# A change to a kernel

A Trainium2 kernel in Tile for eight cores. Each change is traced through the code before it is run; then its result is given, and at the end why.

## The inputs

From the reference program:

~~~python
kernel_name = 'mk_decoder_postln_d1_seqx_r4_31ab53'
~~~

The reference program's inputs, by name, type and shape, before any split over the cores:

~~~text
x: bfloat16 [4, 512, 512]
ctx_2048: bfloat16 [4, 512, 512]
L0_attn_ln_g: bfloat16 [512]
L0_attn_ln_b: bfloat16 [512]
L0_attn_Wq: bfloat16 [512, 512]
L0_attn_bq: bfloat16 [512]
L0_attn_Wk: bfloat16 [512, 512]
L0_attn_bk: bfloat16 [512]
L0_attn_Wv: bfloat16 [512, 512]
L0_attn_bv: bfloat16 [512]
L0_attn_Wo: bfloat16 [512, 512]
L0_attn_bo: bfloat16 [512]
L0_ffn_router_weight: bfloat16 [512, 64]
L0_ffn_gate_proj: bfloat16 [64, 512, 192]
L0_ffn_up_proj: bfloat16 [64, 512, 192]
L0_ffn_down_proj: bfloat16 [64, 192, 512]
~~~

## The kernel

This version passes the check below. Parts that the changes do not touch are left out, as marked.

~~~python
import numpy as np
import concourse.bass as bass
import concourse.tile as tile
from concourse import mybir
BF = mybir.dt.bfloat16
F16 = mybir.dt.float16
F32 = mybir.dt.float32
I32 = mybir.dt.int32
U32 = mybir.dt.uint32
ALU = mybir.AluOpType
AF = mybir.ActivationFunctionType
AX = mybir.AxisListType.X
GROUPS = [list(range(8))]
NEG = -1.0e9
SCALE = 1.0 / float(np.sqrt(32.0))
def input_shard_spec():
    b = ("core_a", "core_b")
    e = ("core_a", "core_b", "hbm")
    return {
        "x": (b, None, None),
        "ctx_2048": (b, None, None),
        "L0_ffn_gate_proj": (e, None, None),
        "L0_ffn_up_proj": (e, None, None),
        "L0_ffn_down_proj": (e, None, None),
    }
def _consts():
# ... lines 27 to 32 left out
    iotas = np.tile(np.repeat(np.arange(16.0), 8), 16)[None, :].repeat(128, 0)
# ... lines 34 to 44 left out
    trash = np.tile(2049.0 + p[:, None] + 128.0 * np.arange(2)[None, :], (1, 8))
    return cb.astype(np.float32), ch.astype(np.float32), trash.astype(np.float32)
def kernel(tc, ins, outs):
    nc = tc.nc
# ... lines 49 to 54 left out
    for c in range(8):
        aux[c, 1, :, 0:128] = NEG if c % 2 == 0 else 0.0
        aux[c, 2, :, 128:256] = 0.0 if c % 2 == 0 else NEG
    import ml_dtypes
    cb_d = nc.inline_tensor(cb_np, name="cst_b")
# ... lines 60 to 63 left out
    with contextlib.ExitStack() as es:
        W = es.enter_context(tc.sbuf_pool(name="w", bufs=1))
        wk = es.enter_context(tc.sbuf_pool(name="wk", bufs=2))
        es_at = contextlib.ExitStack()
        AT = es_at.enter_context(tc.sbuf_pool(name="at", bufs=1))
        ps = es.enter_context(tc.psum_pool(name="ps", bufs=1))
        def pa(name, shape=(128, 512), dt=F32):
            return ps.tile(list(shape), dt, tag="a", bufs=3, name=name)
        def pb(name):
            return ps.tile([128, 1024], F32, tag="b", bufs=2, name=name)
        om = ps.tile([128, 512], F32, tag="o", bufs=1, name="om")
        EV = mybir.EngineType
        es_m = contextlib.ExitStack()
# ... lines 77 to 79 left out
        wu = W.tile([128, 512], BF, name="wu")
        nc.vector.memset(wu[:], 0.0)
        half = W.tile([128, 4], F32, name="half")
# ... lines 83 to 87 left out
        xk = AT.tile([128, 4, 512], BF, name="xk")
        for i in range(4):
            xd = nc.sync.dma_start(out=xk[:, i, :], in_=ins["x"][0, bass.ds(blk[i], 128), :])
        id32 = W.tile([128, 128], F32, name="id32")
        nc.scalar.dma_start(out=id32[:], in_=cb_d[:, 0:128])
        gb = W.tile([128, 2, 4], BF, name="gb")
        nc.scalar.dma_start(out=gb[:, 0, :], in_=ins["L0_attn_ln_g"][:].rearrange("(p k) -> p k", k=4))
        nc.scalar.dma_start(out=gb[:, 1, :], in_=ins["L0_attn_ln_b"][:].rearrange("(p k) -> p k", k=4))
        def wload(name, eng, pat="(p k) n -> p k n"):
            t = AT.tile([128, 4, 512], BF, tag=name, name=name)
            kw = {"k": 4} if "(p k)" in pat else {"m": 4}
            eng.dma_start(out=t[:], in_=ins[name][:, :].rearrange(pat, **kw))
            return t
        st1 = AT.tile([128, 16, 768], BF, name="st1")
        st2 = AT.tile([128, 16, 768], BF, name="st2")
# ... lines 103 to 105 left out
        cb = W.tile([128, 512], BF, name="cb")
# ... lines 107 to 111 left out
        brow = AT.tile([12, 128], BF, name="brow")
        for i, n in enumerate(("bq", "bk", "bv")):
            nc.sync.dma_start(out=brow[4 * i:4 * i + 4, :], in_=ins["L0_attn_" + n][:].rearrange("(m p) -> m p", m=4))
        ctx = AT.tile([128, 4, 512], BF, name="ctx")
# ... lines 116 to 118 left out
        gbf = W.tile([128, 2, 4], F32, name="gbf")
        vh = AT.tile([128, 4, 16, 33], BF, name="vh")
        vl = AT.tile([128, 4, 16, 33], BF, name="vl")
        v2 = AT.tile([128, 4, 16, 33], BF, name="v2")
        pg = nc.dram_tensor("pg", [2304, 512], BF)
        xg = nc.dram_tensor("xg", [2048, 512], BF)
        def warm(n):
            for _ in range(n):
                nc.tensor.matmul(om[:, 392:512], wu[:, 0:128], wu[:, 0:120], start=True, stop=True)
        def ln_rs(mv):
            rs = wk.tile([128, 1], F32, tag="rs", bufs=8, name="rs")
            nc.gpsimd.tensor_scalar_add(rs[:], mv[:, 1:2], 1e-5)
            nc.gpsimd.tensor_tensor(rs[:], rs[:], half[:, 0:1], ALU.pow)
            return rs
        def ln_stats(y):
            st = wk.tile([128, 6], F32, tag="st", bufs=4, name="st")
            nc.vector.bn_stats(st[:], y)
            mv = wk.tile([128, 2], F32, tag="mv", bufs=8, name="mv")
            nc.vector.bn_aggr(mv[:], st[:])
            return mv, ln_rs(mv)
        def ln_apply(dst, y, mv, rs):
            nc.vector.tensor_scalar(dst, y, mv[:, 0:1], rs[:, 0:1], ALU.subtract, ALU.mult)
        warm(70)
        xn = AT.tile([128, 4, 512], F32, tag="A", name="xn")
        mv4 = wk.tile([128, 4, 2], F32, bufs=1, name="mv4")
        rs4 = wk.tile([128, 4], F32, bufs=1, name="rs4")
        nb4 = wk.tile([128, 4], F32, bufs=1, name="nb4")
        def stats4(i):
            st = wk.tile([128, 6], F32, tag="st", bufs=4, name="st")
            nc.vector.bn_stats(st[:], xk[:, i, :])
            nc.vector.bn_aggr(mv4[:, i, :], st[:])
        def rs_nb(i, n):
            r = rs4[:, i:i + n]
            nc.gpsimd.tensor_scalar_add(r, mv4[:, i:i + n, 1], 1e-5)
            nc.gpsimd.tensor_tensor(r, r, half[:, 0:n], ALU.pow)
        def nb_xn(i, n):
            nc.vector.scalar_tensor_tensor(nb4[:, i:i + n], mv4[:, i:i + n, 0], -1.0, rs4[:, i:i + n], ALU.mult, ALU.mult)
            for j in range(i, i + n):
                nc.scalar.activation(out=xn[:, j, :], in_=xk[:, j, :], func=AF.Identity, scale=rs4[:, j:j + 1], bias=nb4[:, j:j + 1])
# ... lines 158 to 168 left out
        xh = AT.tile([128, 4, 512], BF, tag="B", name="xh")
        xl = AT.tile([128, 4, 512], BF, tag="C", name="xl")
        for k in range(4):
# ... lines 172 to 176 left out
            if k:
                warm(2)
            nc.scalar.activation(out=xh[:, k, :], in_=tp[:], func=AF.Identity, scale=gbf[:, 0, k:k + 1])
            nc.vector.scalar_tensor_tensor(xl[:, k, :], tp[:], gbf[:, 0, k:k + 1], xh[:, k, :], ALU.mult, ALU.subtract)
        bps = pa("bps", [128, 12], BF)
        nc.tensor.transpose(bps[:], brow[:], ident[0:12, 0:12])
        bcol = W.tile([128, 12], F32, name="bcol")
        nc.vector.tensor_copy(bcol[:], bps[:])
        cbp = om[:, 0:12]
        def bias(i, w_):
            for m in range(4):
                for k in range(4):
                    nc.tensor.matmul(cbp[:, 4 * i + m:4 * i + m + 1], w_[:, k, 128 * m:128 * (m + 1)], gb[:, 1, k:k + 1], start=(k == 0), stop=(k == 3))
        bias(0, wq)
        bias(1, wkk)
        nc.vector.tensor_tensor(bcol[:, 0:8], bcol[:, 0:8], cbp[:, 0:8], ALU.add)
        wo = wload("L0_attn_Wo", nc.scalar, "(m p) n -> p m n")
        borow = AT.tile([1, 512], BF, name="borow")
        nc.scalar.dma_start(out=borow[:], in_=ins["L0_attn_bo"][:].rearrange("(o n) -> o n", o=1))
        wr = W.tile([128, 4, 64], BF, name="wr")
# ... lines 197 to 203 left out
        dn = [AT.tile([128, 4, 768], BF, tag=f"D{i}", name=f"dn{i}") for i in range(3)]
        def own(t, k):
            return t[:, k, :].rearrange("p (a o t) -> p a o t", a=2, o=2)[:, :, 0, :]
        st1v = st1[:].rearrange("p (m r) t -> p m r t", r=4)
        for mp in range(2):
            ms = slice(2 * mp, 2 * mp + 2)
            for m in (2 * mp, 2 * mp + 1):
                kp = pb("kp")
                cols = slice(128 * m, 128 * (m + 1))
                for k in range(4):
                    nc.tensor.matmul(kp[:, 0:512], wkk[:, k, cols], xh[:, k, :], start=(k == 0), stop=False)
                    nc.tensor.matmul(kp[:, 0:512], wkk[:, k, cols], xl[:, k, :], start=False, stop=(k == 3))
                for k in range(4):
                    qo = kp[:, 512:768].rearrange("p (a t) -> p a t", a=2)
                    nc.tensor.matmul(qo, wq[:, k, cols], own(xh, k), start=(k == 0), stop=False)
                    nc.tensor.matmul(qo, wq[:, k, cols], own(xl, k), start=False, stop=(k == 3))
                nc.scalar.activation(out=dn[0][:, m, 256:768], in_=kp[:, 0:512], func=AF.Identity, bias=bcol[:, 4 + m:5 + m])
                nc.vector.scalar_tensor_tensor(dn[1][:, m, 256:768], kp[:, 0:512], bcol[:, 4 + m:5 + m], dn[0][:, m, 256:768], ALU.add, ALU.subtract)
                nc.gpsimd.tensor_copy(dn[2][:, m, 256:768], dn[0][:, m, 256:768])
                nc.scalar.activation(out=dn[0][:, m, 0:256], in_=kp[:, 512:768], func=AF.Identity, bias=bcol[:, m:m + 1])
                nc.vector.scalar_tensor_tensor(dn[2][:, m, 0:256], kp[:, 512:768], bcol[:, m:m + 1], dn[0][:, m, 0:256], ALU.add, ALU.subtract)
                nc.gpsimd.tensor_copy(dn[1][:, m, 0:256], dn[0][:, m, 0:256])
            for b3 in range(3):
                for r in range(4):
                    eng = (nc.scalar if mp == 0 else nc.sync, nc.gpsimd, nc.sync)[b3]
                    eng.dma_start(out=st1v[32 * b3:32 * b3 + 32, ms, r, :], in_=dn[b3][32 * r:32 * r + 32, ms, :])
        cT = AT.tile([128, 4, 512], BF, tag="A", name="cT")
        st2v = st2[:].rearrange("p (m r) t -> p m r t", r=4)
        def ctxt(m):
            tp = pa("tpc", [128, 512], BF)
            for i in range(4):
                nc.tensor.transpose(tp[:, 128 * i:128 * (i + 1)], ctx[:, i, 128 * m:128 * (m + 1)], ident)
            nc.scalar.copy(cT[:, m, :], tp[:])
            if m == 3:
                for r in range(4):
                    for row in (0, 32):
                        nc.gpsimd.dma_start(out=st2v[row:row + 32, :, r, 256:768], in_=cT[32 * r:32 * r + 32, :, :])
        vps = {}
        def vproj(i, half_):
            if half_ == 0:
                vps[i] = pa("vp")
            vp = vps[i]
            for k in (0, 1) if half_ == 0 else (2, 3):
                nc.tensor.matmul(vp[:], xh[:, k, 128 * i:128 * (i + 1)], wv[:, k, :], start=(k == 0), stop=False)
                nc.tensor.matmul(vp[:], xl[:, k, 128 * i:128 * (i + 1)], wv[:, k, :], start=False, stop=(k == 3))
            if half_ == 1:
                vp3 = vp[:].rearrange("p (h d) -> p h d", h=16)
                nc.scalar.copy(vh[:, i, :, 0:32], vp3)
                nc.vector.tensor_tensor(vl[:, i, :, 0:32], vp3, vh[:, i, :, 0:32], ALU.subtract)
        def vbias():
            bias(2, wv)
            nc.vector.tensor_tensor(bcol[:, 8:12], bcol[:, 8:12], cbp[:, 8:12], ALU.add)
            for m in range(4):
                nc.vector.tensor_copy(bvr[:, 0, m, :], bcol[:, 8 + m:9 + m].to_broadcast([128, 128]))
                nc.vector.tensor_scalar(bvr[:, 1, m, :], bvr[:, 0, m, :], -1.0, bcol[:, 8 + m:9 + m], ALU.mult, ALU.add)
        nc.gpsimd.memset(v2[:, :, :, 32:33], 1.0)
        for i in range(4):
            nc.gpsimd.tensor_copy(v2[:, i, :, 0:32], ctx[:, i, :].rearrange("p (h d) -> p h d", h=16))
        gw = W.tile([128, 8, 4, 192], BF, name="gw")
        uw = W.tile([128, 8, 4, 192], BF, name="uw")
        d0 = W.tile([128, 8, 512], BF, name="d0")
        d1 = W.tile([128, 8, 512], BF, name="d1")
        gu1 = W.tile([128, 8, 4, 128], BF, name="gu1")
        ch = W.tile([128, 2336], F16, name="ch")
        trash = W.tile([128, 16], F32, name="trash")
        nc.gpsimd.dma_start(out=ch[:], in_=ch_d[:, :])
        nc.gpsimd.dma_start(out=trash[:], in_=tr_d[:, :])
        bvr = AT.tile([128, 2, 4, 128], BF, name="bvr")
        def g_load(q):
            e2 = slice(2 * q, 2 * q + 2)
            nc.sync.dma_start(out=gw[:, e2], in_=ins["L0_ffn_gate_proj"][e2, :, :].rearrange("e (p k) n -> p e k n", k=4))
            nc.gpsimd.tensor_copy(gu1[:, e2, :, 0:64], gw[:, e2, :, 128:192])
        def u_load(q):
            e2 = slice(2 * q, 2 * q + 2)
            nc.sync.dma_start(out=uw[:, e2], in_=ins["L0_ffn_up_proj"][e2, :, :].rearrange("e (p k) n -> p e k n", k=4))
            nc.gpsimd.tensor_copy(gu1[:, e2, :, 64:128], uw[:, e2, :, 128:192])
        def d_load(q):
            e4 = slice(4 * q, 4 * q + 4)
            nc.sync.dma_start(out=d0[:, e4], in_=ins["L0_ffn_down_proj"][e4, 0:128, :].rearrange("e p n -> p e n"))
            nc.sync.dma_start(out=d1[0:64, e4], in_=ins["L0_ffn_down_proj"][e4, 128:192, :].rearrange("e p n -> p e n"))
        def z_load(a, n):
            nc.sync.dma_start(out=pg[128 * a:128 * (a + n), :].rearrange("(a p) d -> p a d", p=128), in_=wu[:].unsqueeze(1).to_broadcast([128, n, 512]))
# ... lines 286 to 295 left out
        class Attention:
            def __init__(self, sx, r0, vs, post):
                self.sx, self.r0, self.vs, self.post = sx, r0, vs, post
                self.nm, self.P = {}, {}
            def q(self, hd, a):
                return self.sx[:, hd, 128 * a:128 * a + 128]
            def k(self, hd, lo, hi):
                return self.sx[:, hd, 256 + lo:256 + hi]
            def p1(self, a, u):
                g, c = u // 4, u % 4
                if c == 0:
                    self.nm[a, g] = wk.tile([128, 8 if a == 0 else 4], BF, tag=f"nm{a}", bufs=3, name="nm")
                xa = pa("s1")
                if a == 0:
                    for j in range(2):
                        hd = 2 * u + j
                        nc.tensor.matmul(xa[:, 256 * j:256 * j + 256], self.q(hd, 0), self.k(hd, 0, 256), start=True, stop=True)
                        nc.tensor.matmul(xa[:, 256 * j:256 * j + 128], ident, tri, start=False, stop=True, skip_group_check=True)
                    nc.vector.reduce_max(self.nm[a, g][:, 2 * c:2 * c + 2], xa[:].rearrange("p (j k) -> p j k", j=2), axis=AX, negate=True)
                else:
                    nc.tensor.matmul(xa[:], self.q(u, 1), self.k(u, 0, 512), start=True, stop=True)
                    nc.tensor.matmul(xa[:, 256:384], ident, tri, start=False, stop=True, skip_group_check=True)
                    nc.vector.reduce_max(self.nm[a, g][:, c:c + 1], xa[:], axis=AX, negate=True)
            def row(self, a, g):
                n = 8 if a == 0 else 4
                mt = om[0:n, 264:392]
                nc.tensor.matmul(mt, self.nm[a, g][:], ident, start=True, stop=True)
                mts = wk.tile([8, 128], BF, tag="mts", bufs=3, name="mts")
                nc.vector.tensor_copy(mts[0:n, :], mt)
                rd = nc.sync.dma_start(out=self.sx[self.r0:self.r0 + 1, n * g:n * g + n, 128 * a:128 * a + 128], in_=mts[0:n, :])
                with tc.issue_after(rd.ins):
                    paced.pop(0)()
            def s2(self, a, u):
                tt = pb("s2")
                nk = 2 if a == 0 else 4
                for j in range(8 // nk):
                    hd = 8 // nk * u + j
                    for kb in range(nk):
                        c0 = 128 * (nk * j + kb)
                        nc.tensor.matmul(tt[:, c0:c0 + 128], self.k(hd, 128 * kb, 128 * kb + 128), self.q(hd, a), start=True, stop=True)
                        if kb == 2 * a:
                            nc.tensor.matmul(tt[:, c0:c0 + 128], tri, ident, start=False, stop=True, skip_group_check=True)
                t = AT.tile([128, 1024], F16, tag="pT", bufs=5, name="pT")
                nc.scalar.activation(out=t[:], in_=tt[:], func=AF.Exp, scale=SCALE)
                self.P[a, u] = t
            def av(self, a, g):
                n, nk = (8, 2) if a == 0 else (4, 4)
                o0 = 0 if a == 0 else 132 * (g % 2)
                o = om[:, o0:o0 + 33 * n].rearrange("p (i d) -> p i d", i=n)
                for i in range(n):
                    src = self.P[a, 2 * g + 2 * i // n]
                    i2 = i % (n // 2)
                    c, tot = 0, nk * len(self.vs)
                    for kb in range(nk):
                        c0 = 128 * (nk * i2 + kb)
                        for v_ in self.vs:
                            nc.tensor.matmul(o[:, i, :], src[:, c0:c0 + 128], v_[:, kb, n * g + i, :], start=(c == 0), stop=(c == tot - 1))
                            c += 1
                rc = wk.tile([128, 8, 1], F32, tag="rc", bufs=2, name="rc")
                nc.vector.reciprocal(rc[:, 0:n], o[:, :, 32:33])
                aof = wk.tile([128, 256], F32, tag="aof", bufs=2, name="aof")
                nc.vector.tensor_tensor(aof[:, 0:32 * n].rearrange("p (i d) -> p i d", i=n), o[:, :, 0:32], rc[:, 0:n].to_broadcast([128, n, 32]), ALU.mult)
                self.post(a, g, aof[:, 0:32 * n])
        aoT = AT.tile([128, 4, 2, 2, 128], BF, tag="B", name="aoT")
        hls = {}
        def post1(a, g, aof):
            w_ = 256 if a == 0 else 128
            hl = wk.tile([128, 2, 256], BF, tag="hl", bufs=4, name="hl")
            nc.scalar.copy(hl[:, 0, 0:w_], aof)
            nc.vector.tensor_tensor(hl[:, 1, 0:w_], aof, hl[:, 0, 0:w_], ALU.subtract)
            for m in range(w_ // 128):
                hls[a, w_ // 128 * g + m] = hl[:, :, 128 * m:128 * m + 128]
        xr = AT.tile([128, 2, 512], F32, tag="L0_attn_Wk", name="xr")
        xrp = AT.tile([128, 2, 2, 512], BF, tag="L0_attn_Wq", name="xrp")
        def resid():
            cps = pa("cps")
            for m in range(4):
                for f in range(2):
                    nc.tensor.matmul(cps[:], bvr[:, f, m, :], wo[:, m, :], start=(m == 0 and f == 0), stop=False)
            nc.tensor.matmul(cps[:], cb[0:1, 384:512], borow[:], start=False, stop=True)
            for a in range(2):
                nc.vector.tensor_tensor(xr[:, a, :], cps[:], xk[:, 2 * a, :], ALU.add)
                nc.gpsimd.tensor_copy(xrp[:, a, 0, :], xr[:, a, :])
                nc.gpsimd.tensor_tensor(xrp[:, a, 1, :], xr[:, a, :], xrp[:, a, 0, :], ALU.subtract)
        yps = {}
        def aot(a, ms):
            tp = pa("tpo", [128, 4, 2, 128], BF)
            for i, m in enumerate(ms):
                for f in range(2):
                    nc.tensor.transpose(tp[:, i, f, :], hls[a, m][:, f, :], ident)
            nc.scalar.copy(aoT[:, ms[0]:ms[-1] + 1, a], tp[:, 0:len(ms)])
        def wom(a, ms):
            if 0 in ms:
                yps[a] = pa("yp")
                for f in range(2):
                    nc.tensor.matmul(yps[a][:], ident, xrp[:, a, f, :], start=(f == 0), stop=False)
            for m in ms:
                for f in range(2):
                    nc.tensor.matmul(yps[a][:], aoT[:, m, a, f, :], wo[:, m, :], start=False, stop=(m == 3 and f == 1))
        x1 = AT.tile([128, 2, 512], F32, tag="A", name="x1")
        x1hls = AT.tile([128, 2, 16, 64], BF, tag="D0", name="x1hls")
        def ln1(a):
            yp = yps[a]
            mv, rs = ln_stats(yp[:])
            nb = wk.tile([128, 1], F32, tag="nb", bufs=4, name="nb")
            nc.vector.scalar_tensor_tensor(nb[:], mv[:, 0:1], -1.0, rs[:], ALU.mult, ALU.mult)
            v = lambda t: t.rearrange("p (h d) -> p h d", h=16)
            nc.scalar.activation(out=x1hls[:, a, :, 0:32], in_=v(yp[:]), func=AF.Identity, scale=rs[:, 0:1], bias=nb[:, 0:1])
            ln_apply(x1[:, a, :], yp[:], mv, rs)
            nc.vector.tensor_tensor(x1hls[:, a, :, 32:64], v(x1[:, a, :]), x1hls[:, a, :, 0:32], ALU.subtract)
        def x1t(a):
            for g in range(2):
                tq = pa("tpq", [64, 8, 128], BF)
                for i in range(8):
                    nc.tensor.transpose(tq[:, i, :], x1hls[:, a, 8 * g + i, :], ident)
                (nc.scalar.copy if g == 0 else nc.vector.tensor_copy)(st2[0:64, 8 * g:8 * g + 8, 128 * a:128 * a + 128], tq[:])
        y2 = AT.tile([128, 2, 512], F32, tag="L0_attn_Wv", name="y2")
        ysts = wk.tile([128, 2, 4, 6], F32, bufs=1, name="ysts")
        def post2(a, g, aof):
            w_ = 256 if a == 0 else 128
            cols = slice(w_ * g, w_ * g + w_)
            (nc.vector if a == 1 and g == 3 else nc.gpsimd).tensor_tensor(y2[:, a, cols], aof, x1[:, a, cols], ALU.add)
            nc.vector.bn_stats(ysts[:, a, g, :], y2[:, a, cols])
        x2f = W.tile([128, 2, 512], F32, name="x2f")
        x2 = W.tile([128, 2, 512], BF, name="x2")
        x2T = AT.tile([128, 4, 256], F32, tag="C", name="x2T")
        wr32 = W.tile([128, 4, 64], F32, name="wr32")
        nc.gpsimd.tensor_copy(wr32[:], wr[:])
        wt = W.tile([128, 8, 2, 8], BF, name="wt")
        m8 = W.tile([128, 2, 8], F32, name="m8")
        nm = W.tile([128, 2], F32, name="nmr")
        sm = W.tile([128, 2], F32, name="sm")
        ex = W.tile([128, 2, 64], F32, name="ex")
        em = W.tile([128, 2, 64], F32, name="em")
        def ln2(a):
            mv = wk.tile([128, 2], F32, tag="mv", bufs=8, name="mv")
            nc.vector.bn_aggr(mv[:], ysts[:, a, 0:2 + 2 * a, :].rearrange("p m s -> p (m s)"))
            rs = ln_rs(mv)
            ln_apply(x2f[:, a, :], y2[:, a, :], mv, rs)
        def x2t(a):
            tq = pa("tpr", [128, 4, 128])
            for k in range(4):
                nc.tensor.transpose(tq[:, k, :], x2f[:, a, k::4], id32[:])
            nc.scalar.copy(x2T[:, :, 128 * a:128 * (a + 1)], tq[:])
            nc.gpsimd.tensor_copy(x2[:, a, :], x2f[:, a, :])
        def router(a):
            lp = pa("lp", [128, 64])
            for k in range(4):
                nc.tensor.matmul(lp[:], x2T[:, k, 128 * a:128 * (a + 1)], wr32[:, k, :], start=(k == 0), stop=(k == 3))
            nc.vector.max(m8[:, a, :], lp[:])
            nc.vector.tensor_scalar_mul(nm[:, a:a + 1], m8[:, a, 0:1], -1.0)
            nc.scalar.activation(out=ex[:, a, :], in_=lp[:], func=AF.Exp, bias=nm[:, a:a + 1])
            nc.vector.tensor_scalar_max(ex[:, a, :], ex[:, a, :], 1e-30)
            nc.vector.scalar_tensor_tensor(em[:, a, :], lp[:], m8[:, a, 7:8], ex[:, a, :], ALU.is_ge, ALU.mult, accum_out=sm[:, a:a + 1])
            nc.vector.reciprocal(sm[:, a:a + 1], sm[:, a:a + 1])
            nc.vector.tensor_scalar_mul(wt[:, :, a, :], em[:, a, :].rearrange("p (s e) -> p s e", s=8), sm[:, a:a + 1])
        s_, c_ = Attention(st1, 96, (vh, vl), post1), Attention(st2, 64, (v2,), post2)
        plan = [
            ("V00 V01 Q0 Q1 V10 Q2 Q3 V11 P0 P1 R00 P2 P3 V20 Q4 Q5 R10 S00 Q6 V21 S01 Q7 C0 P4 P5 A00 R01 P6 S10 P7 V30 P8 S11 V31 P9 R11 S02", s_),
            ("P10 C1 P11 A10 S03 VB P12 R12 S12 P13 A01 P14 C2 S13 P15 RS T00 A11 C3 R13 S14 T01 S15 W0 N0 A12 S16 S17", s_),
            ("X0", s_), ("Q0 Q1", c_), ("A13 T10 W10", s_), ("Q2 Q3", c_), ("T11 W11 N1", s_), ("Q4 Q5 R00 Q6 Q7 S00 R01 S01", c_),
            ("X1", s_), ("P0 P1 S02 P2 S03 P3 A00 P4 R10 P5 A01 P6 P7 S10 P8 R11 P9 L0 S11 P10 P11 S12 M0 A10 P12 R12 P13 S13 O0 P14 A11 P15 S14 R13 S15 A12 S16 S17 A13 L1", c_),
        ]
        for ops, at in plan:
            for op in ops.split():
                k_, v_ = op[0], op[1:]
                if op == "VB":
                    vbias()
                elif op == "RS":
                    resid()
                elif k_ == "P":
                    at.p1(1, int(v_))
                elif k_ == "Q":
                    at.p1(0, int(v_))
                elif k_ == "R":
                    at.row(int(v_[0]), int(v_[1]))
                elif k_ == "S":
                    at.s2(int(v_[0]), int(v_[1]))
                elif k_ == "A":
                    at.av(int(v_[0]), int(v_[1]))
                elif k_ == "C":
                    ctxt(int(v_))
                elif k_ == "V":
                    vproj(int(v_[0]), int(v_[1]))
                elif k_ == "T":
                    aot(int(v_[0]), {"00": [0, 1], "01": [2, 3], "10": [0, 1, 2], "11": [3]}[v_])
                elif k_ == "W":
                    wom(int(v_[0]), {"0": [0, 1, 2, 3], "10": [0, 1, 2], "11": [3]}[v_])
                elif k_ == "N":
                    ln1(int(v_))
                elif k_ == "X":
                    x1t(int(v_))
                elif k_ == "L":
                    ln2(int(v_))
                elif k_ == "M":
                    x2t(int(v_))
                elif k_ == "O":
                    router(int(v_))
        warm(10)
        x2t(1)
        warm(4)
        router(1)
        warm(28)
        sj = wk.tile([128, 1], F32, name="sj")
        nc.scalar.activation(out=sj[:], in_=sm[:, 1:2], func=AF.Silu)
        wall = W.tile([128, 8, 2, 8], BF, name="wall")
        with tc.collective(replica_groups=GROUPS, shared_outs=[wall[:], xg[:, :]], sems=3) as cc:
# ... lines 503 to 505 left out
            for a in range(2):
                incs.append(cc.remote_dma_broadcast_einops(xg[1024 * a:1024 * (a + 1), :], x2[:, a, :], remote_sem=cc.sems[1 + a],
                                                           repeat="R p d -> S (R p) d"))
            cc.wait_inc(cc.sems[0], i1, acquire=[wall[:]])
# ... lines 510 to 512 left out
        MO = es.enter_context(tc.sbuf_pool(name="mo", bufs=1, reuse_waits="tile"))
        x2l = MO.tile([128, 2, 512], BF, name="x2l")
        for a in range(2):
            nc.gpsimd.tensor_tensor(x2l[:, a, :], x2f[:, a, :], x2[:, a, :], ALU.subtract)
        wl = W.tile([128, 16, 8], F16, name="wl")
        mk = W.tile([128, 16, 8], BF, name="mk")
        wv4 = wall[:].rearrange("p (b h) a e -> p b h a e", h=2)
        for bk, (hh, a) in enumerate(((0, 0), (1, 0), (1, 1), (0, 1))):
            nc.vector.tensor_single_scalar(mk[:].rearrange("p (b k) e -> p b k e", k=4)[:, :, bk, :], wv4[:, :, hh, a, :], 0.0, ALU.is_gt)
        pp = pa("pos")
        nc.tensor.matmul(pp[:, 0:128], ustr, mk[:].rearrange("p c e -> p (c e)"), start=True, stop=False)
        for c in range(15):
            nc.tensor.matmul(pp[:, 8 * (c + 1):128].rearrange("p (c e) -> p c e", e=8), ones,
                             mk[:, c:c + 1, :].to_broadcast([128, 15 - c, 8]), start=False, stop=(c == 14))
        for bk, (hh, a) in enumerate(((0, 0), (1, 0), (1, 1), (0, 1))):
            nc.vector.tensor_copy(wl[:].rearrange("p (b k) e -> p b k e", k=4)[:, :, bk, :], wv4[:, :, hh, a, :])
        off = W.tile([128, 128], F32, name="off")
        nc.vector.tensor_scalar(off[:], mk[:].rearrange("p c e -> p (c e)"), -4096.0, 4096.0, ALU.mult, ALU.add)
        pi = W.tile([128, 128], I32, name="pi")
        nc.vector.tensor_tensor(pi[:], pp[:, 0:128], off[:], ALU.add)
        hi_i = W.tile([128, 2, 128], I32, name="hi_i")
        nc.vector.tensor_single_scalar(hi_i[:, 0, :], pi[:], 4, ALU.arith_shift_right)
        nc.vector.tensor_single_scalar(hi_i[:, 1, :], pi[:], 15, ALU.bitwise_and)
        hl16 = W.tile([128, 2, 128], F16, name="hl16")
        nc.vector.tensor_copy(hl16[:], hi_i[:])
        H = MO.tile([128, 16, 128], F16, name="H")
        L = MO.tile([128, 16, 128], F16, name="L")
        RW = MO.tile([128, 2, 16, 128], F16, name="RW")
# ... lines 541 to 548 left out
        for f in range(2):
            D = pa("D", [128, 128])
# ... lines 551 to 553 left out
        E2 = MO.tile([128, 2, 8, 2, 16], F16, name="E2")
        E3 = MO.tile([128, 2, 16, 16], F32, name="E3")
        S = W.tile([128, 2, 16], F32, name="S")
        gidx = W.tile([128, 16], U32, name="gidx")
        tz = W.tile([128, 16], F32, name="tz")
        sidx = W.tile([128, 16], U32, name="sidx")
        S2 = pa("S2")
        for f in range(2):
            nc.vector.tensor_tensor(E2[:, f], Ds[f][:].rearrange("p (s e o) -> p e o s", e=8, o=1).to_broadcast([128, 8, 2, 16]),
                                    emask.unsqueeze(3).to_broadcast([128, 8, 2, 16]), ALU.mult)
            nc.tensor.matmul(S2[:, 256 * f:256 * f + 256], rmat, E2[:, f].rearrange("p e b s -> p (e b s)"), start=True, stop=True)
            nc.vector.tensor_tensor(E3[:, f], S2[:, 256 * f:256 * f + 256].rearrange("p (x s) -> p x s", s=16), lomask.unsqueeze(1).to_broadcast([128, 16, 16]), ALU.mult)
            nc.vector.reduce_sum(S[:, f, :], E3[:, f], axis=AX)
            if f == 0:
                nc.vector.tensor_scalar(gidx[:], S[:, 0, :], -1.0, 0.0, ALU.add, ALU.max)
                warm(24)
        nc.vector.scalar_tensor_tensor(tz[:], S[:, 0, :], 0.0, trash[:], ALU.is_equal, ALU.mult)
        nc.vector.scalar_tensor_tensor(sidx[:], S[:, 0, :], -1.0, tz[:], ALU.add, ALU.add)
        es_x = contextlib.ExitStack()
        es_x.enter_context(tc.manual_schedule(engines={EV.Pool}))
        xs, xeTs, gps, hs_, scat = {}, {}, {}, {}, {}
        hbuf = [MO.tile([128, 512], BF, name=f"hbuf{i}") for i in range(3)]
        for i in range(3):
            nc.vector.memset(hbuf[i][64:128, 256:512], 0.0)
        def gather(e):
            for b in range(2):
                xs[e, b] = MO.tile([128, 512], BF, tag="xs", bufs=16, name="xs")
                nc.gpsimd.indirect_dma_start(out=xs[e, b][:], out_offset=None, in_=xg[:, :],
                                             in_offset=bass.IndirectOffsetOnAxis(ap=gidx[:, 2 * e + b:2 * e + b + 1], axis=0))
        def xpose(e):
            tp = pa("tpe", [128, 4, 256], BF)
            for b in range(2):
                for k in range(4):
                    nc.tensor.transpose(tp[:, k, 128 * b:128 * (b + 1)], xs[e, b][:, k::4], ident)
            xeTs[e] = MO.tile([128, 4, 256], BF, tag="xeT", bufs=3, name="xeT")
            nc.vector.tensor_copy(xeTs[e][:], tp[:])
        def gateup(e):
            gp = pb("gp")
            for w_, off_ in ((gw[:, e, :, 0:128], 0), (uw[:, e, :, 0:128], 256), (gu1[:, e], 512)):
                for k in range(4):
                    nc.tensor.matmul(gp[:, off_:off_ + 256], w_[:, k, :], xeTs[e][:, k, :], start=(k == 0), stop=(k == 3))
            s0 = MO.tile([128, 512], BF, tag="s0", bufs=2, name="s0")
            hh = hbuf[e % 3]
            nc.scalar.activation(out=s0[:, 0:256], in_=gp[:, 0:256], func=AF.Silu)
            nc.vector.tensor_tensor(hh[:, 0:256], s0[:, 0:256], gp[:, 256:512], ALU.mult)
            nc.scalar.activation(out=s0[0:64, 256:512], in_=gp[0:64, 512:768], func=AF.Silu)
            nc.vector.tensor_tensor(hh[0:64, 256:512], s0[0:64, 256:512], gp[64:128, 512:768], ALU.mult)
            hs_[e] = hh
        def down(e):
            for b in range(2):
                yp = pa("yp2")
                nc.tensor.matmul(yp[:], hs_[e][:, 128 * b:128 * b + 128], d0[:, e, :], start=True, stop=False)
                nc.tensor.matmul(yp[:], hs_[e][:, 256 + 128 * b:256 + 128 * b + 128], d1[:, e, :], start=False, stop=True)
                ys = MO.tile([128, 512], BF, tag="ys", bufs=12, name="ys")
                nc.scalar.activation(out=ys[:], in_=yp[:], func=AF.Copy, scale=S[:, 1, 2 * e + b:2 * e + b + 1])
                scat[e, b] = ys
        def scatter(e):
            first = None
            for b in range(2):
                c = 2 * e + b
                di = nc.gpsimd.indirect_dma_start(out=pg[:, :], out_offset=bass.IndirectOffsetOnAxis(ap=sidx[:, c:c + 1], axis=0),
                                                  in_=scat[e, b][:], in_offset=None, compute_op=ALU.add)
                if b == 1:
                    tc.declare_no_dep(di.ins, first.ins, reason="the two halves of an expert hold different tokens")
                first = di
# ... lines 619 to 632 left out
        part = MO.tile([128, 2, 8, 512], BF, name="part")
# ... lines 634 to 647 left out
        xo = MO.tile([128, 2, 512], BF, name="xo")
# ... lines 649 to 656 left out
        fin = MO.tile([128, 2, 8, 512], BF, name="fin")
# ... lines 658 to 670 left out
~~~

## The check

Each version is built for the chip and then run in the instruction-level simulator with its race detector on. The run must end, and the outputs must be finite and agree with the reference within bounds. A version can fail by a data race, a semaphore race, a deadlock, NaN or inf, wrong values, a read of memory that it has not written, or a refusal by the build. The simulator fills memory that was never written with NaN and refuses most reads of bytes that still belong to an earlier tile. Tile gives a tile its slot at its first write; tiles of one tag take their slots in the order in which the code first writes them, while other ready work may be reordered; a deadlock over slots is found when the kernel is built.

## Change 1, to the kernel above

~~~diff
--- before.py
+++ after.py
@@ -69,8 +69,10 @@
         ps = es.enter_context(tc.psum_pool(name="ps", bufs=1))
         def pa(name, shape=(128, 512), dt=F32):
             return ps.tile(list(shape), dt, tag="a", bufs=3, name=name)
-        def pb(name):
-            return ps.tile([128, 1024], F32, tag="b", bufs=2, name=name)
+        def pb(name, shape=(128, 512), dt=F32):
+            return ps.tile(list(shape), dt, tag="b", bufs=3, name=name)
+        def py(name):
+            return ps.tile([128, 512], F32, tag="y", bufs=1, name=name)
         om = ps.tile([128, 512], F32, tag="o", bufs=1, name="om")
         EV = mybir.EngineType
         es_m = contextlib.ExitStack()
@@ -208,20 +210,20 @@
         for mp in range(2):
             ms = slice(2 * mp, 2 * mp + 2)
             for m in (2 * mp, 2 * mp + 1):
-                kp = pb("kp")
+                kp, qp = pa("kp"), pb("qp")
                 cols = slice(128 * m, 128 * (m + 1))
                 for k in range(4):
-                    nc.tensor.matmul(kp[:, 0:512], wkk[:, k, cols], xh[:, k, :], start=(k == 0), stop=False)
-                    nc.tensor.matmul(kp[:, 0:512], wkk[:, k, cols], xl[:, k, :], start=False, stop=(k == 3))
+                    nc.tensor.matmul(kp[:], wkk[:, k, cols], xh[:, k, :], start=(k == 0), stop=False)
+                    nc.tensor.matmul(kp[:], wkk[:, k, cols], xl[:, k, :], start=False, stop=(k == 3))
                 for k in range(4):
-                    qo = kp[:, 512:768].rearrange("p (a t) -> p a t", a=2)
+                    qo = qp[:, 0:256].rearrange("p (a t) -> p a t", a=2)
                     nc.tensor.matmul(qo, wq[:, k, cols], own(xh, k), start=(k == 0), stop=False)
                     nc.tensor.matmul(qo, wq[:, k, cols], own(xl, k), start=False, stop=(k == 3))
-                nc.scalar.activation(out=dn[0][:, m, 256:768], in_=kp[:, 0:512], func=AF.Identity, bias=bcol[:, 4 + m:5 + m])
-                nc.vector.scalar_tensor_tensor(dn[1][:, m, 256:768], kp[:, 0:512], bcol[:, 4 + m:5 + m], dn[0][:, m, 256:768], ALU.add, ALU.subtract)
+                nc.scalar.activation(out=dn[0][:, m, 256:768], in_=kp[:], func=AF.Identity, bias=bcol[:, 4 + m:5 + m])
+                nc.vector.scalar_tensor_tensor(dn[1][:, m, 256:768], kp[:], bcol[:, 4 + m:5 + m], dn[0][:, m, 256:768], ALU.add, ALU.subtract)
                 nc.gpsimd.tensor_copy(dn[2][:, m, 256:768], dn[0][:, m, 256:768])
-                nc.scalar.activation(out=dn[0][:, m, 0:256], in_=kp[:, 512:768], func=AF.Identity, bias=bcol[:, m:m + 1])
-                nc.vector.scalar_tensor_tensor(dn[2][:, m, 0:256], kp[:, 512:768], bcol[:, m:m + 1], dn[0][:, m, 0:256], ALU.add, ALU.subtract)
+                nc.scalar.activation(out=dn[0][:, m, 0:256], in_=qp[:, 0:256], func=AF.Identity, bias=bcol[:, m:m + 1])
+                nc.vector.scalar_tensor_tensor(dn[2][:, m, 0:256], qp[:, 0:256], bcol[:, m:m + 1], dn[0][:, m, 0:256], ALU.add, ALU.subtract)
                 nc.gpsimd.tensor_copy(dn[1][:, m, 0:256], dn[0][:, m, 0:256])
             for b3 in range(3):
                 for r in range(4):
@@ -230,7 +232,7 @@
         cT = AT.tile([128, 4, 512], BF, tag="A", name="cT")
         st2v = st2[:].rearrange("p (m r) t -> p m r t", r=4)
         def ctxt(m):
-            tp = pa("tpc", [128, 512], BF)
+            tp = pb("tpc", [128, 512], BF)
             for i in range(4):
                 nc.tensor.transpose(tp[:, 128 * i:128 * (i + 1)], ctx[:, i, 128 * m:128 * (m + 1)], ident)
             nc.scalar.copy(cT[:, m, :], tp[:])
@@ -241,7 +243,7 @@
         vps = {}
         def vproj(i, half_):
             if half_ == 0:
-                vps[i] = pa("vp")
+                vps[i] = pb("vp")
             vp = vps[i]
             for k in (0, 1) if half_ == 0 else (2, 3):
                 nc.tensor.matmul(vp[:], xh[:, k, 128 * i:128 * (i + 1)], wv[:, k, :], start=(k == 0), stop=False)
@@ -303,7 +305,7 @@
                 return self.sx[:, hd, 256 + lo:256 + hi]
             def p1(self, a, u):
                 g, c = u // 4, u % 4
-                if c == 0:
+                if (a, g) not in self.nm:
                     self.nm[a, g] = wk.tile([128, 8 if a == 0 else 4], BF, tag=f"nm{a}", bufs=3, name="nm")
                 xa = pa("s1")
                 if a == 0:
@@ -328,14 +330,14 @@
             def s2(self, a, u):
                 tt = pb("s2")
                 nk = 2 if a == 0 else 4
-                for j in range(8 // nk):
-                    hd = 8 // nk * u + j
+                for j in range(4 // nk):
+                    hd = 4 // nk * u + j
                     for kb in range(nk):
                         c0 = 128 * (nk * j + kb)
                         nc.tensor.matmul(tt[:, c0:c0 + 128], self.k(hd, 128 * kb, 128 * kb + 128), self.q(hd, a), start=True, stop=True)
                         if kb == 2 * a:
                             nc.tensor.matmul(tt[:, c0:c0 + 128], tri, ident, start=False, stop=True, skip_group_check=True)
-                t = AT.tile([128, 1024], F16, tag="pT", bufs=5, name="pT")
+                t = AT.tile([128, 512], F16, tag="pT", bufs=10, name="pT")
                 nc.scalar.activation(out=t[:], in_=tt[:], func=AF.Exp, scale=SCALE)
                 self.P[a, u] = t
             def av(self, a, g):
@@ -343,8 +345,8 @@
                 o0 = 0 if a == 0 else 132 * (g % 2)
                 o = om[:, o0:o0 + 33 * n].rearrange("p (i d) -> p i d", i=n)
                 for i in range(n):
-                    src = self.P[a, 2 * g + 2 * i // n]
-                    i2 = i % (n // 2)
+                    src = self.P[a, 4 * g + 4 * i // n]
+                    i2 = i % (n // 4)
                     c, tot = 0, nk * len(self.vs)
                     for kb in range(nk):
                         c0 = 128 * (nk * i2 + kb)
@@ -368,7 +370,7 @@
         xr = AT.tile([128, 2, 512], F32, tag="L0_attn_Wk", name="xr")
         xrp = AT.tile([128, 2, 2, 512], BF, tag="L0_attn_Wq", name="xrp")
         def resid():
-            cps = pa("cps")
+            cps = py("cps")
             for m in range(4):
                 for f in range(2):
                     nc.tensor.matmul(cps[:], bvr[:, f, m, :], wo[:, m, :], start=(m == 0 and f == 0), stop=False)
@@ -379,14 +381,14 @@
                 nc.gpsimd.tensor_tensor(xrp[:, a, 1, :], xr[:, a, :], xrp[:, a, 0, :], ALU.subtract)
         yps = {}
         def aot(a, ms):
-            tp = pa("tpo", [128, 4, 2, 128], BF)
+            tp = pb("tpo", [128, 4, 2, 128], BF)
             for i, m in enumerate(ms):
                 for f in range(2):
                     nc.tensor.transpose(tp[:, i, f, :], hls[a, m][:, f, :], ident)
             nc.scalar.copy(aoT[:, ms[0]:ms[-1] + 1, a], tp[:, 0:len(ms)])
         def wom(a, ms):
             if 0 in ms:
-                yps[a] = pa("yp")
+                yps[a] = py("yp")
                 for f in range(2):
                     nc.tensor.matmul(yps[a][:], ident, xrp[:, a, f, :], start=(f == 0), stop=False)
             for m in ms:
@@ -405,7 +407,7 @@
             nc.vector.tensor_tensor(x1hls[:, a, :, 32:64], v(x1[:, a, :]), x1hls[:, a, :, 0:32], ALU.subtract)
         def x1t(a):
             for g in range(2):
-                tq = pa("tpq", [64, 8, 128], BF)
+                tq = pb("tpq", [64, 8, 128], BF)
                 for i in range(8):
                     nc.tensor.transpose(tq[:, i, :], x1hls[:, a, 8 * g + i, :], ident)
                 (nc.scalar.copy if g == 0 else nc.vector.tensor_copy)(st2[0:64, 8 * g:8 * g + 8, 128 * a:128 * a + 128], tq[:])
@@ -433,13 +435,13 @@
             rs = ln_rs(mv)
             ln_apply(x2f[:, a, :], y2[:, a, :], mv, rs)
         def x2t(a):
-            tq = pa("tpr", [128, 4, 128])
+            tq = pb("tpr", [128, 4, 128])
             for k in range(4):
                 nc.tensor.transpose(tq[:, k, :], x2f[:, a, k::4], id32[:])
             nc.scalar.copy(x2T[:, :, 128 * a:128 * (a + 1)], tq[:])
             nc.gpsimd.tensor_copy(x2[:, a, :], x2f[:, a, :])
         def router(a):
-            lp = pa("lp", [128, 64])
+            lp = pb("lp", [128, 64])
             for k in range(4):
                 nc.tensor.matmul(lp[:], x2T[:, k, 128 * a:128 * (a + 1)], wr32[:, k, :], start=(k == 0), stop=(k == 3))
             nc.vector.max(m8[:, a, :], lp[:])
@@ -450,47 +452,38 @@
             nc.vector.reciprocal(sm[:, a:a + 1], sm[:, a:a + 1])
             nc.vector.tensor_scalar_mul(wt[:, :, a, :], em[:, a, :].rearrange("p (s e) -> p s e", s=8), sm[:, a:a + 1])
         s_, c_ = Attention(st1, 96, (vh, vl), post1), Attention(st2, 64, (v2,), post2)
-        plan = [
-            ("V00 V01 Q0 Q1 V10 Q2 Q3 V11 P0 P1 R00 P2 P3 V20 Q4 Q5 R10 S00 Q6 V21 S01 Q7 C0 P4 P5 A00 R01 P6 S10 P7 V30 P8 S11 V31 P9 R11 S02", s_),
-            ("P10 C1 P11 A10 S03 VB P12 R12 S12 P13 A01 P14 C2 S13 P15 RS T00 A11 C3 R13 S14 T01 S15 W0 N0 A12 S16 S17", s_),
-            ("X0", s_), ("Q0 Q1", c_), ("A13 T10 W10", s_), ("Q2 Q3", c_), ("T11 W11 N1", s_), ("Q4 Q5 R00 Q6 Q7 S00 R01 S01", c_),
-            ("X1", s_), ("P0 P1 S02 P2 S03 P3 A00 P4 R10 P5 A01 P6 P7 S10 P8 R11 P9 L0 S11 P10 P11 S12 M0 A10 P12 R12 P13 S13 O0 P14 A11 P15 S14 R13 S15 A12 S16 S17 A13 L1", c_),
-        ]
-        for ops, at in plan:
-            for op in ops.split():
-                k_, v_ = op[0], op[1:]
-                if op == "VB":
-                    vbias()
-                elif op == "RS":
-                    resid()
-                elif k_ == "P":
-                    at.p1(1, int(v_))
-                elif k_ == "Q":
-                    at.p1(0, int(v_))
-                elif k_ == "R":
-                    at.row(int(v_[0]), int(v_[1]))
-                elif k_ == "S":
-                    at.s2(int(v_[0]), int(v_[1]))
-                elif k_ == "A":
-                    at.av(int(v_[0]), int(v_[1]))
-                elif k_ == "C":
-                    ctxt(int(v_))
-                elif k_ == "V":
-                    vproj(int(v_[0]), int(v_[1]))
-                elif k_ == "T":
-                    aot(int(v_[0]), {"00": [0, 1], "01": [2, 3], "10": [0, 1, 2], "11": [3]}[v_])
-                elif k_ == "W":
-                    wom(int(v_[0]), {"0": [0, 1, 2, 3], "10": [0, 1, 2], "11": [3]}[v_])
-                elif k_ == "N":
-                    ln1(int(v_))
-                elif k_ == "X":
-                    x1t(int(v_))
-                elif k_ == "L":
-                    ln2(int(v_))
-                elif k_ == "M":
-                    x2t(int(v_))
-                elif k_ == "O":
-                    router(int(v_))
+        plan = """
+            s.VB s.V10 s.V00 s.RS s.Q1 s.Q2 s.Q3 s.V01 s.Q0 s.V11 s.Q5 s.Q6 s.R00 s.Q4 s.Q7 s.V20 s.P0 s.P7 s.V21 s.R01 s.S01 s.P3
+            s.S02 s.S03 s.P4 s.S00 s.P14 s.V30 s.S05 s.A00 s.S04 s.S07 s.P1 s.S06 s.P6 s.P5 s.P8 s.A01 s.P2 s.R11 s.T00 s.P10 s.V31
+            s.P12 s.C3 s.T01 s.R10 s.P9 s.S17 s.P11 s.W0 s.S10 s.N0 s.R12 s.S11 s.S13 s.S12 s.P13 s.S14 s.P15 s.S15 s.A10 s.R13
+            s.S16 s.S18 s.S111 w4 s.S19 s.S110 w8 s.S114 s.A11 s.S115 s.S112 s.S113 s.A12 s.X0 s.A13 s.T10 s.C2 c.Q6 s.W10 s.T11
+            c.Q7 c.Q3 s.W11 c.Q0 s.N1 c.Q2 c.Q5 s.C1 s.C0 c.Q4 c.Q1 w17 c.R01 w22 s.X1 c.R00 w3 c.S04 c.S05 c.S07 c.P4 c.P0 c.P1
+            c.S06 c.P9 c.S01 c.P3 c.P2 c.S02 c.P7 c.A01 c.P5 c.S00 c.R10 c.P10 c.P6 c.S03 c.P11 c.P8 c.R11 c.P13 c.S11 c.S12 c.P14
+            c.S13 c.R12 c.P15 c.S10 c.P12 c.S14 c.S16 c.S15 c.A00 c.S17 c.S19 c.R13 c.S111 c.S110 c.A10 c.S18 c.L0 w11 c.A11 c.S113
+            c.S112 c.S115 c.A12 c.S114 c.M0 c.A13 c.O0 c.L1 w47 w9
+        """
+        for op in plan.split():
+            if op[0] == "w":
+                warm(int(op[1:]))
+                continue
+            at = s_ if op[0] == "s" else c_
+            k_, v_ = op[2], op[3:]
+            if v_ == "B":
+                vbias()
+            elif v_ == "S":
+                resid()
+            elif k_ == "P":
+                at.p1(1, int(v_))
+            elif k_ == "Q":
+                at.p1(0, int(v_))
+            elif k_ in "RSAV":
+                {"R": at.row, "S": at.s2, "A": at.av, "V": vproj}[k_](int(v_[0]), int(v_[1:]))
+            elif k_ == "T":
+                aot(int(v_[0]), {"00": [0, 1], "01": [2, 3], "10": [0, 1, 2], "11": [3]}[v_])
+            elif k_ == "W":
+                wom(int(v_[0]), {"0": [0, 1, 2, 3], "10": [0, 1, 2], "11": [3]}[v_])
+            else:
+                {"C": ctxt, "N": ln1, "X": x1t, "L": ln2, "M": x2t, "O": router}[k_](int(v_))
         warm(10)
         x2t(1)
         warm(4)
@@ -588,16 +581,16 @@
             xeTs[e] = MO.tile([128, 4, 256], BF, tag="xeT", bufs=3, name="xeT")
             nc.vector.tensor_copy(xeTs[e][:], tp[:])
         def gateup(e):
-            gp = pb("gp")
-            for w_, off_ in ((gw[:, e, :, 0:128], 0), (uw[:, e, :, 0:128], 256), (gu1[:, e], 512)):
+            gp, gq = pb("gp"), pb("gq", [128, 256])
+            for w_, dst in ((gw[:, e, :, 0:128], gp[:, 0:256]), (uw[:, e, :, 0:128], gp[:, 256:512]), (gu1[:, e], gq[:])):
                 for k in range(4):
-                    nc.tensor.matmul(gp[:, off_:off_ + 256], w_[:, k, :], xeTs[e][:, k, :], start=(k == 0), stop=(k == 3))
+                    nc.tensor.matmul(dst, w_[:, k, :], xeTs[e][:, k, :], start=(k == 0), stop=(k == 3))
             s0 = MO.tile([128, 512], BF, tag="s0", bufs=2, name="s0")
             hh = hbuf[e % 3]
             nc.scalar.activation(out=s0[:, 0:256], in_=gp[:, 0:256], func=AF.Silu)
             nc.vector.tensor_tensor(hh[:, 0:256], s0[:, 0:256], gp[:, 256:512], ALU.mult)
-            nc.scalar.activation(out=s0[0:64, 256:512], in_=gp[0:64, 512:768], func=AF.Silu)
-            nc.vector.tensor_tensor(hh[0:64, 256:512], s0[0:64, 256:512], gp[64:128, 512:768], ALU.mult)
+            nc.scalar.activation(out=s0[0:64, 256:512], in_=gq[0:64, :], func=AF.Silu)
+            nc.vector.tensor_tensor(hh[0:64, 256:512], s0[0:64, 256:512], gq[64:128, :], ALU.mult)
             hs_[e] = hh
         def down(e):
             for b in range(2):
~~~

### Trace

1. Hunks in order.
 - PSUM: tag "b" becomes three [128,512] F32 tiles; new tag "y" has one; "a" keeps 3 and "o" 1.
 - K/Q projection: `kp` goes to "a" and `qp` to "b".
 - `ctxt`: `tpc` moves to "b". The rest of the function, including `if m == 3:`, is not in the diff.
 - `vproj`: `vp` moves to "b".
 - `p1`: `nm` is made on the first unit of a group in any order.
 - `s2`/`av`: 512-column units, "pT" bufs 10.
 - `resid`, `wom`: "y". `aot`, `x1t`, `x2t`, `router`: "b".
 - Plan: one new order, with units out of number order, and a new dispatcher.
 - `gateup`: `gp` and `gq`, both in "b".

2. PSUM space. One bank is 2 KiB per partition and there are 8. Before: a 3, b 2×2, o 1 = 8. After: a 3, b 3, y 1, o 1 = 8. `tpo` is 4·2·128·2 B = 2048 B, `tpq` 8·128·2 = 2048 B, `tpr` 2048 B. All fit one bank.

3. Projection. `kp[:]` is 512 columns and `qp[:, 0:256]` is 256. Each group starts at k==0 in its own bank, and the PSUM page of the Trainium skill says that a first matmul clears bits over its own bank only, so the split separates the two groups. Readers use the same renamed slices. Closed.

4. `s2`/`av` indices. For a=0, nk=2: j in 0..1, hd=2u+j, u=0..7. `av` takes `4*g + 4*i//8`: i=0,1 give 4g, i=7 gives 4g+3, and `i % 2` selects the half. Heads are 8g+i on both sides. For a=1, nk=4: hd=u, source 4g+i, i2=0. Consistent. The dispatcher's `int(v_[1:])` turns "S111" into (1, 11), which is right.

5. "pT" has 10 slots. Do live tiles exceed that? In the c part before A00: S01, S02, S00, S03, S11, S12, S13, S10, S14, S16, S15, which is 11. The Exp of S15 waits for a slot, while A00 on the PE needs only units 0 to 3, which are already made, and its reads release slots. No cycle there.

6. `nm` for a=1 has 3 slots. The s order has first units P0 (g0), P7 (g1), P14 (g3), then P8 (g2), with R11 and R10 after P8. The reduce of P8 waits for R11. R11's matmul writes `om`, after A01's Vector reads of that bank. If Vector work may be reordered, A01's reads and P2's reduce go ahead and R11 runs. If the left-out manual schedule (lines 77 to 79) pins Vector, this is a cycle. The printed lines leave it open.

7. Row order. R00 follows Q0 to Q3, R01 follows Q4 to Q7, R11 follows P4 to P7, R10 follows P0 to P3, R12 follows P8 to P11, and R13 follows P12 to P15. Each S follows its row. There are twelve `paced.pop(0)` calls, as before.

8. `vproj`: V30 takes a "b" slot, and S05, S04, S07, S06 and T00 come before V31. Two slots remain for them if slots come from a free pool. The previous version had V20 and V21 with Q4, Q5, Q6 between them in a 3-slot tag, which shows that slots are not in strict rotation. No stall that cannot end.

9. `ctxt`. Old order: C0, C1, C2, C3. New order: `s.C3`, later `s.C2`, then `s.C1 s.C0`. The unchanged body ends with
 `if m == 3:` ... `nc.gpsimd.dma_start(out=st2v[row:row + 32, :, r, 256:768], in_=cT[32 * r:32 * r + 32, :, :])`.
 Question: does the DMA still see all four m? At C3 only `cT[:, 3, :]` has been written. The DMA reads m=0, 1, 2 as well. Those writes come later in the code, so tracked dependencies give write-after-read, not read-after-write. The bytes are those of `xn`, the earlier tile of tag "A". That is a read of another tile's data, and heads 0 to 11 of the context keys would be wrong as well.

10. Does that read get as far as running? `cT` and `x1` share tag "A", declared in `AT` with bufs=1. `x1` is first written in `ln1(0)`, by `ln_apply(x1[:, a, :], yp[:], mv, rs)`, at `s.N0`. That write needs `cT` released, and a release depends on all accessors of `cT`. The accessors include `nc.scalar.copy(cT[:, m, :], tp[:])` of C2, C1 and C0. In the plan: C3, ..., W0, S10, N0, ..., X0, A13, T10, C2, ..., C1, C0. So N0 waits for work that the code places after it. In the old order C3 stood before N0 and after C0 to C2, so this wait could be met.

11. Can C2 be brought forward to break it? C2's `tpc` is now `pb("tpc", ...)`, in tag "b". X0's `tpq` is also in "b" and stands before C2. Tiles of one tag are first written in code order, so `tpc` of C2 cannot be written before `tpq` of X0. X0's transposes read `x1hls[:, a, 8 * g + i, :]`, all 64 columns. Columns 32:64 are written by
 `nc.vector.tensor_tensor(x1hls[:, a, :, 32:64], v(x1[:, a, :]), x1hls[:, a, :, 0:32], ALU.subtract)`,
 which reads `x1`. The chain is: `x1` write → needs `cT` released → needs C2's copy → needs `tpc` of C2 → needs `tpq` of X0 first written → needs `x1hls` → needs `x1`. It closes on itself, and it does not depend on which engines the left-out lines pin.

12. Remaining places. `xr` and `xrp` reuse the tags of Wk and Wq; RS now runs early, but all reads of `wkk` and `wq` come before the plan, so they release. `bvr` is written in VB before RS reads it. The "y" tag: `cps` is read before W0's `yp`, and `yps[0]` is read at N0 before W10's `yp`. In `gateup`, `gq[64:128, :]` is a one-bank PSUM operand paired with an SBUF operand, with the same partition ranges as before; only one tensor input is in PSUM. Fine.

13. Weighing. Two faults come from one plan order: the DMA at C3 reads three quarters of `cT` unwritten, and the slot of tag "A" is in a cycle through tag "b". The cycle is found while slots are assigned at build, before any instruction runs, and needs no assumption about manual scheduling. The stale read would be met only if a schedule existed. The `nm1` question of step 6 is possible but not needed. The forecast is a deadlock over slots at build.

Verdict before the run: it deadlocks (chance of passing: 3 in 100).

### Result

The version deadlocked.

~~~text
concourse.bass_interp.DeadlockException: Deadlock detected!
Tile x1_494 (needed by I-941, InstTensorScalarPtr from kernel.py::142) is waiting for a slot of tag 'A' of pool 'at' (bufs=1); all of that tag's slots are held by cT_473.
If the tiles on a line above must be live at the same time, raise bufs= for their tag or give some of them another tag.
Core 0, ins I-942, InstTensorTensor from kernel.py::407 deadlocked waiting for instruction I-941, InstTensorScalarPtr from kernel.py::142 to complete in instruction I-942
Core 0, ins I-1205, InstMatmult from kernel.py::412 deadlocked waiting for instruction I-942, InstTensorTensor from kernel.py::407 to complete in instruction I-1205
Core 0, ins I-1206, InstMatmult from kernel.py::412 deadlocked waiting for instruction I-942, InstTensorTensor from kernel.py::407 to complete in instruction I-1206
Core 0, ins I-1206, InstMatmult from kernel.py::412 deadlocked waiting for instruction I-1205, InstMatmult from kernel.py::412 to start in instruction I-1206
Core 0, ins I-1207, InstMatmult from kernel.py::412 deadlocked waiting for instruction I-1206, InstMatmult from kernel.py::412 to start in instruction I-1207
Core 0, ins I-1208, InstMatmult from kernel.py::412 deadlocked waiting for instruction 
~~~

## Trying a fix

Steps 9 to 11 found this: x1_494, written by I-941 for `s.N0`, waits for tag 'A' held by cT_473, whose later accessors are `s.C2`, `s.C1` and `s.C0`. I-942 and I-1205 are the chain's `x1hls` write and X0 transpose. C0 to C2 must precede C3; `c.Q6` also needs those keys.

~~~diff
--- before.py
+++ after.py
@@ -456,7 +456,7 @@
             s.VB s.V10 s.V00 s.RS s.Q1 s.Q2 s.Q3 s.V01 s.Q0 s.V11 s.Q5 s.Q6 s.R00 s.Q4 s.Q7 s.V20 s.P0 s.P7 s.V21 s.R01 s.S01 s.P3
             s.S02 s.S03 s.P4 s.S00 s.P14 s.V30 s.S05 s.A00 s.S04 s.S07 s.P1 s.S06 s.P6 s.P5 s.P8 s.A01 s.P2 s.R11 s.T00 s.P10 s.V31
-            s.P12 s.C3 s.T01 s.R10 s.P9 s.S17 s.P11 s.W0 s.S10 s.N0 s.R12 s.S11 s.S13 s.S12 s.P13 s.S14 s.P15 s.S15 s.A10 s.R13
-            s.S16 s.S18 s.S111 w4 s.S19 s.S110 w8 s.S114 s.A11 s.S115 s.S112 s.S113 s.A12 s.X0 s.A13 s.T10 s.C2 c.Q6 s.W10 s.T11
-            c.Q7 c.Q3 s.W11 c.Q0 s.N1 c.Q2 c.Q5 s.C1 s.C0 c.Q4 c.Q1 w17 c.R01 w22 s.X1 c.R00 w3 c.S04 c.S05 c.S07 c.P4 c.P0 c.P1
+            s.P12 s.C0 s.C1 s.C2 s.C3 s.T01 s.R10 s.P9 s.S17 s.P11 s.W0 s.S10 s.N0 s.R12 s.S11 s.S13 s.S12 s.P13 s.S14 s.P15 s.S15 s.A10 s.R13
+            s.S16 s.S18 s.S111 w4 s.S19 s.S110 w8 s.S114 s.A11 s.S115 s.S112 s.S113 s.A12 s.X0 s.A13 s.T10 c.Q6 s.W10 s.T11
+            c.Q7 c.Q3 s.W11 c.Q0 s.N1 c.Q2 c.Q5 c.Q4 c.Q1 w17 c.R01 w22 s.X1 c.R00 w3 c.S04 c.S05 c.S07 c.P4 c.P0 c.P1
             c.S06 c.P9 c.S01 c.P3 c.P2 c.S02 c.P7 c.A01 c.P5 c.S00 c.R10 c.P10 c.P6 c.S03 c.P11 c.P8 c.R11 c.P13 c.S11 c.S12 c.P14
             c.S13 c.R12 c.P15 c.S10 c.P12 c.S14 c.S16 c.S15 c.A00 c.S17 c.S19 c.R13 c.S111 c.S110 c.A10 c.S18 c.L0 w11 c.A11 c.S113
~~~

All four copies now precede both the DMAs at C3 and N0, so `cT` can be released before `x1` is written, and the context keys are complete before `c.Q6`. Space totals stay the same. Four `tpc` tiles pass through the three slots of tag "b", each freed by its own copy. A second fault in the later c part, such as the eleventh "pT" unit at S15, could still show, but A00 needs no result of S15. Chance of passing: 85 in 100.

The patched version passed the check.

The pass confirms that the slot cycle is gone with C0 to C3 ahead of N0; the patched version was not run on a chip. It does not show that moving all three was needed. The patch cures the fault and gives up the change's late places for C2, C1 and C0. "C0 to C2 must precede C3" holds only while `ctxt` keeps `if m == 3:`, a test to mend before another reorder. The try's "`c.Q6` also needs those keys" is wrong for C0 to C2: `c.Q6` reads heads 12 and 13, whose keys come from m = 3. The first unit in the order that needs a key of C0 to C2 is `c.Q3`, with heads 6 and 7 from m = 1.

## Why change 1 failed

A one-slot tag passes to its next tile only after every accessor of the first, and tiles of one tag are first written in code order; both rules come from the check's text on slots and the release rule in step 10. Before the change, C0 to C3 all stood ahead of N0, with C3 last, which protected both the slot and the DMAs behind `if m == 3:`.

On a chip. The build stops while the instructions are being ordered, so no program exists and nothing reaches a chip.

The trace in hindsight. Step 11 decided it, and it holds: the cycle closes through two tags. The message confirms the slot holder and the links up to the transposes; it does not print the `tpc` link.

Step 9's second fault, DMAs at C3 reading m = 0 to 2 of `cT` before they are written, never ran. The patched version lacks it, because C3 now comes last of the four.

Step 6 left open whether Vector is pinned, on left-out lines. The patched version keeps that order: s.P0, P7, P14 and P8 open four groups on three slots, with R11 after P8 and A01. Its pass speaks against a pinned Vector order.

To carry over. When a plan of operations is reordered, check every tag that has more tiles than slots: all accessors of a tile whose slot a later tile needs must be reachable without that later tile, including through the first-write order of other tags. Also check any "last index" test such as `if m == 3:` against the new order.
